# A change to a kernel

A Trainium2 kernel in raw Bass for eight cores. Each change is traced through the code before it is run; then its result is given, and at the end why.

## The inputs

From the reference program:

~~~python
kernel_name = 'mk_seq_preln_d1_jaxref_2048_250bc4'
def setup_inputs(seed: int = 0):
    np.random.seed(seed)
    _w = jnp.asarray
    def _L0_attn_setup():
        import jax, jax.numpy as jnp
        import numpy as np
        N_HEADS = 16
        N_KV_HEADS = 4
        HEAD_DIM = 128
        D_MODEL = 2048
        SINK = 4
        WINDOW = 256
        B, T = (2, 2048)
        def _sink_window_mask(t: int) -> jnp.ndarray:
            pos = jnp.arange(t)
            q = pos[:, None]
            k = pos[None, :]
            return (k <= q) & ((k < SINK) | (k >= q - WINDOW + 1))
        def _masked_softmax(scores: jnp.ndarray, mask: jnp.ndarray) -> jnp.ndarray:
            floor = jnp.finfo(scores.dtype).min
            ms = jnp.where(mask, scores, floor)
            row_max = jnp.max(ms, axis=-1, keepdims=True)
            row_max = jnp.where(jnp.isfinite(row_max), row_max, jnp.zeros_like(row_max))
            ex = jnp.exp(ms - row_max) * mask.astype(scores.dtype)
            denom = jnp.maximum(jnp.sum(ex, axis=-1, keepdims=True), 1e-09)
            return ex / denom
        key = jax.random.key(seed)
        k0, k1, k2, k3, k4 = jax.random.split(key, 5)
        s = 1.0 / np.sqrt(D_MODEL)
        return {'x': jax.random.normal(k0, (B, T, D_MODEL), dtype=jnp.float32), 'wq': jax.random.normal(k1, (N_HEADS * HEAD_DIM, D_MODEL), dtype=jnp.float32) * s, 'wk': jax.random.normal(k2, (N_KV_HEADS * HEAD_DIM, D_MODEL), dtype=jnp.float32) * s, 'wv': jax.random.normal(k3, (N_KV_HEADS * HEAD_DIM, D_MODEL), dtype=jnp.float32) * s, 'wo': jax.random.normal(k4, (D_MODEL, N_HEADS * HEAD_DIM), dtype=jnp.float32) * s}
    _L0_attn_in = _L0_attn_setup()
    def _L0_ffn_setup():
        import jax, jax.numpy as jnp
        import numpy as np
        HIDDEN = 2048
        INTER = 5632
        B, S = (2, 2048)
        def _ternary(key, shape):
            return jax.random.randint(key, shape, -1, 2).astype(jnp.float32)
        key = jax.random.key(seed)
        ks = jax.random.split(key, 7)
        x = jax.random.normal(ks[0], (B, S, HIDDEN), dtype=jnp.float32)
        gate_w = _ternary(ks[1], (INTER, HIDDEN))
        up_w = _ternary(ks[2], (INTER, HIDDEN))
        down_w = _ternary(ks[3], (HIDDEN, INTER))
        gate_s = jax.random.uniform(ks[4], (INTER,), minval=0.01, maxval=0.1, dtype=jnp.float32)
        up_s = jax.random.uniform(ks[5], (INTER,), minval=0.01, maxval=0.1, dtype=jnp.float32)
        down_s = jax.random.uniform(ks[6], (HIDDEN,), minval=0.01, maxval=0.1, dtype=jnp.float32)
        return {'x': x, 'gate_w': gate_w, 'up_w': up_w, 'down_w': down_w, 'gate_s': gate_s, 'up_s': up_s, 'down_s': down_s}
    _L0_ffn_in = _L0_ffn_setup()
    _d = {
        "L0_attn_x": _L0_attn_in["x"],
        "L0_attn_wq": _L0_attn_in["wq"],
        "L0_attn_wk": _L0_attn_in["wk"],
        "L0_attn_wv": _L0_attn_in["wv"],
        "L0_attn_wo": _L0_attn_in["wo"],
        "L0_ffn_gate_w": _L0_ffn_in["gate_w"],
        "L0_ffn_up_w": _L0_ffn_in["up_w"],
        "L0_ffn_down_w": _L0_ffn_in["down_w"],
        "L0_ffn_gate_s": _L0_ffn_in["gate_s"],
        "L0_ffn_up_s": _L0_ffn_in["up_s"],
        "L0_ffn_down_s": _L0_ffn_in["down_s"],
    }
    _x0 = _d["L0_attn_x"]
    _d["L0_attn_x"] = jax.random.normal(jax.random.fold_in(jax.random.key(seed), 1), (4, 4096, 2048), dtype=_x0.dtype)
    del _x0
    return _d
~~~

## The kernel

This version passes the check below. Parts that the changes do not touch are left out, as marked.

~~~python
import contextlib
import math
import ml_dtypes
import numpy as np
import concourse.bass as bass
import concourse.mybir as mybir
from concourse.bass_utils import run_bass_kernel_spmd
F32 = mybir.dt.float32
BF16 = mybir.dt.bfloat16
AF = mybir.ActivationFunctionType
ALU = mybir.AluOpType
AX = mybir.AxisListType
D = 2048
DC = 16
NH = 16
NKV = 4
HD = 128
INTER = 5632
IC = 44
TOK = 2048
NT = 16
HALO = 256
SINK = 4
BUF_T = HALO + TOK + SINK
NBT = 19
BT_PAD = 2320
NQI = 16
SPAN = 1024
NSPAN = 2
# ... lines 30 to 32 left out
EPS = 1e-5
def _make_mask(core):
    h = core % 2
    base = h * TOK
# ... lines 37 to 49 left out
    for qi in range(NQI):
        for j in range(SINK):
            if h == 0 and (128 * qi) <= (HALO + j) < (128 * qi + 384):
                continue
# ... lines 54 to 56 left out
def _prep_lhsT(w, oc):
    return np.ascontiguousarray(w.reshape(oc, 128, DC, 128).transpose(0, 3, 2, 1))
def _prep_wvt(wv):
    return np.ascontiguousarray(
        np.ascontiguousarray(wv.T).reshape(DC, 128, 512).transpose(1, 0, 2))
# ... lines 62 to 67 left out
UNITS = NQI * NKV
def _rows(b):
    return SINK if b == NB - 1 else 128
def build_nc():
    nc = bass.Bass("TRN2", target_bir_lowering=False)
    dxo = nc.dram_tensor("xo", [TOK, D], F32, kind="ExternalInput").ap()
    dxh = nc.dram_tensor("xh", [HALO, D], F32, kind="ExternalInput").ap()
    dxs = nc.dram_tensor("xs", [SINK, D], F32, kind="ExternalInput").ap()
    dmask = nc.dram_tensor("mask", [NQI, 128, SC_N], F32, kind="ExternalInput").ap()
    dwqt = nc.dram_tensor("wqt", [16, 128, DC, 128], F32, kind="ExternalInput").ap()
    dwkt = nc.dram_tensor("wkt", [4, 128, DC, 128], F32, kind="ExternalInput").ap()
    dwvt = nc.dram_tensor("wvt", [128, DC, 512], F32, kind="ExternalInput").ap()
    dwot = nc.dram_tensor("wot", [4, 128, 16, 512], F32, kind="ExternalInput").ap()
    dgt = nc.dram_tensor("gt", [IC, 128, DC, 128], F32, kind="ExternalInput").ap()
    dut = nc.dram_tensor("ut", [IC, 128, DC, 128], F32, kind="ExternalInput").ap()
    ddnt = nc.dram_tensor("dnt", [4, 11, 128, 4, 512], F32, kind="ExternalInput").ap()
    dgs = nc.dram_tensor("gsc", [128, IC], F32, kind="ExternalInput").ap()
    dus = nc.dram_tensor("usc", [128, IC], F32, kind="ExternalInput").ap()
    ddsb = nc.dram_tensor("dsb", [128, D], F32, kind="ExternalInput").ap()
# ... lines 87 to 93 stand in the diff
        assert off + SB_BASE + size <= 229376, (name, off + size)
        return nc.alloc_sbuf_tensor_at(name, shape, dtype,
                                       offset=off + SB_BASE).ap()
    idf = sb("idf", 0, [128, 128], F32)
    stats = sb("stats", 512, [128, 24], F32)
# ... lines 99 to 112 stand in the diff
    xnst = [sb(f"xnst_{i}", 129664 + 8192 * i, [128, D], F32)
            for i in range(2)]
    wkt_sb = sb("wkt_sb", 146048, [128, 4, DC, 128], BF16)
    wvt_sb = sb("wvt_sb", 162432, [128, DC, 512], BF16)
    wqb = [sb(f"wqb_{i}", 178816 + 4096 * i, [128, DC, 128], BF16)
           for i in range(2)]
    wot_sb = [sb(f"wot{g}", off, [128, 16, 512], BF16)
              for g, off in enumerate((178816, 140800, 157184, 195200))]
    exb = [sb(f"ex_{i}", 69696 + 800 * i, [128, 392], BF16)
           for i in range(4)]
    prb = [sb(f"pr_{i}", 198336 + 1568 * i, [128, 392], F32)
           for i in range(4)]
    ptb = [sb(f"pt_{i}", 204608 + 4096 * i, [128, 4, 4, 128], BF16)
           for i in range(2)]
# ... lines 127 to 155 stand in the diff
    def a_src(b):
        if b < 2:
            return dxh[128 * b:128 * b + 128]
        if b < 18:
            return dxo[128 * (b - 2):128 * (b - 2) + 128]
        return dxs
    def kgroup(g):
# ... lines 163 to 179 stand in the diff
    st_neg = [stats[:, 8 + i:9 + i] for i in range(4)]
# ... lines 181 to 190 stand in the diff
    c_ld = sem("c_ld")
    wk_ld, wv_ld = sem("wk_ld"), sem("wv_ld")
    x_ld = [sem(f"x_ld{i}") for i in range(3)]
    sum_done, sq_done, stat_done = sem("sum_done"), sem("sq_done"), sem("stat_done")
    sd_done, rs_done, xn_done = sem("sd_done"), sem("rs_done"), sem("xn_done")
    tp_done, xt_act, xt_dve = sem("tp_done"), sem("xt_act"), sem("xt_dve")
    vp_done, v_done = sem("vp_done"), sem("v_done")
    kp_done, k_done = sem("kp_done"), sem("k_done")
    wq_ld = [sem(f"wq_ld{i}") for i in range(2)]
    qp_done, q_done = sem("qp_done"), sem("q_done")
    wo_ld = [sem(f"wo_ld{i}") for i in range(4)]
    mk_ld = [sem(f"mk_ld{i}") for i in range(2)]
    sc_done, mask_done, max_done = sem("sc_done"), sem("mask_done"), sem("max_done")
# ... lines 204 to 224 stand in the diff
        e.dma_start(out=gs_sb, in_=dgs).then_inc(c_ld, 16)
        e.dma_start(out=us_sb, in_=dus).then_inc(c_ld, 16)
        for b in range(NB):
            if b >= 3:
                e.wait_ge(xn_done, b - 2)
            e.dma_start(out=xbuf[b % 3][0:_rows(b), :],
                        in_=a_src(b)).then_inc(x_ld[b % 3], 16)
        for qi in range(NQI):
            if qi < 2:
                e.wait_ge(qp_done, 64)
# ... lines 235 to 301 stand in the diff
        e.dma_start(out=wvt_sb, in_=dwvt, max_dma_last_dim=8192).then_inc(wv_ld, 16)
        for hc in range(16):
            if hc < 2:
                e.wait_ge(xn_done, 18)
            else:
                e.wait_ge(qp_done, 4 * (hc - 1))
            e.dma_start(out=wqb[hc % 2], in_=dwqt[hc],
                        max_dma_last_dim=8192).then_inc(wq_ld[hc % 2], 16)
        e.wait_ge(qp_done, 64)
        e.dma_start(out=wot_sb[0], in_=dwot[0],
                    max_dma_last_dim=8192).then_inc(wo_ld[0], 16)
        for g in range(1, 4):
            if g == 1:
                e.wait_ge(sc_done, 4 * UNITS)
            if g == 3:
# ... lines 317 to 341 stand in the diff
            if s <= NB + 1:
                b = s - 2
                rw = _rows(b)
                e.wait_ge(xn_done, b + 1)
                for hf in range(4):
                    if b >= 1:
                        e.wait_ge(xt_dve if hf % 2 else xt_act, 2 * (b - 1) + hf // 2 + 1)
                    for c in range(4):
                        o = 128 * (4 * hf + c)
                        ins = e.transpose(out=ph(4 + hf)[:, 128 * c:128 * c + rw],
                                          in_=xnst[b % 2][0:rw, o:o + 128],
                                          identity=idf[0:rw, 0:rw])
                    ins.then_inc(tp_done, 1)
            if s < 3:
                continue
# ... lines 357 to 364 left out
            for dc in range(DC):
                ins = e.matmul(ph(b % 2)[0:rw, :],
                               lhsT=xnT[:, dc, 128 * b:128 * b + rw],
                               rhs=wvt_sb[:, dc, :],
                               start=(dc == 0), stop=(dc == DC - 1))
            ins.then_inc(vp_done, 1)
            if b % 4 == 3 or b == NB - 1:
# ... lines 372 to 375 left out
                for hc in range(4):
                    if 4 * g + hc >= 2:
                        e.wait_ge(k_done, 4 * g + hc - 1)
                    for dc in range(DC):
                        ins = e.matmul(ph(2 + hc % 2)[:, 0:ng],
                                       lhsT=wkt_sb[:, hc, dc, :],
                                       rhs=xnT[:, dc, g0:g0 + ng],
                                       start=(dc == 0), stop=(dc == DC - 1))
                    ins.then_inc(kp_done, 1)
        for hc in range(16):
            e.wait_ge(wq_ld[hc % 2], 16 * (hc // 2 + 1))
            for g in range(4):
# ... lines 388 to 390 left out
                for dc in range(DC):
                    ins = e.matmul(ph(4 + n % 2), lhsT=wqb[hc % 2][:, dc, :],
                                   rhs=xnT[:, dc, HALO + 512 * g:HALO + 512 * g + 512],
                                   start=(dc == 0), stop=(dc == DC - 1))
                ins.then_inc(qp_done, 1)
        def p_transposes(u, j):
            n = 4 * u + j
            e.wait_ge(pr_done, n + 1)
            if n >= 2:
                e.wait_ge(pt_done, 2 * (n - 1))
            for s in range(3):
                e.transpose(out=ph(6 + j % 2)[:, 128 * s:128 * s + 128],
                            in_=prb[j][:, 128 * s:128 * s + 128], identity=idf)
            e.transpose(out=ph(6 + j % 2)[0:4, 384:512], in_=prb[j][:, 384:SC_N],
                        identity=idf).then_inc(ptp_done, 1)
        def p_times_v(u):
            qi, kv = divmod(u, NKV)
            bank = ph(4 + u % 2)
# ... lines 409 to 414 left out
            e.matmul(bank, lhsT=vtm[0:4, 18, kv, :], rhs=ptb[u % 2][0:4, 3, :, :],
                     start=False, stop=True).then_inc(pv_done, 1)
# ... lines 417 to 419 left out
        for u in range(UNITS):
            qi, kv = divmod(u, NKV)
            for j in range(4):
                if u:
                    p_transposes(u - 1, j)
                    e.wait_ge(ex_done, 4 * (u - 1) + j + 1)
                q = qall[:, 4 * kv + j, 128 * qi:128 * qi + 128]
                e.matmul(ph(j)[:, 0:384], lhsT=q, rhs=kfm[:, kv, 128 * qi:128 * qi + 384],
                         start=True, stop=True)
                e.matmul(ph(j)[:, 384:SC_N], lhsT=q, rhs=kfm[:, kv, 2304:2308],
                         start=True, stop=True).then_inc(sc_done, 1)
            if u:
                p_times_v(u - 1)
# ... lines 433 to 513 stand in the diff
            if s < NB:
                e.wait_ge(x_ld[s % 3], 16 * (s // 3 + 1))
                e.reduce_sum(st1(s, 0), xbuf[s % 3][0:_rows(s), :], AX.X,
                             negate=True).then_inc(sum_done, 1)
            if 1 <= s <= NB:
                b = s - 1
                nm, sq, mn, m2, ve, var, sd, rs = (st1(b, i) for i in range(8))
                nb = var
                e.wait_ge(sum_done, b + 1)
                e.tensor_scalar_mul(mn, nm, 1.0 / D).then_inc(stat_done, 1)
                e.wait_ge(sq_done, b + 1)
                e.tensor_scalar(ve, sq, 1.0 / D, EPS, ALU.mult, ALU.add).then_inc(stat_done, 1)
# ... lines 526 to 530 left out
                e.reciprocal(rs, sd).then_inc(rs_done, 1)
# ... lines 532 to 536 left out
                e.tensor_scalar(xnst[b % 2][0:_rows(b), :], xbuf[b % 3][0:_rows(b), :],
                                rs, nb, ALU.mult, ALU.add).then_inc(xn_done, 1)
            if s >= 2:
                b = s - 2
                for hf in (1, 3):
                    e.wait_ge(tp_done, 4 * b + hf + 1)
                    view = ph(4 + hf).rearrange("p (c q) -> p c q", c=4)[:, :, 0:_rows(b)]
                    e.tensor_copy(xnT[:, 4 * hf:4 * hf + 4, 128 * b:128 * b + _rows(b)],
                                  view).then_inc(xt_dve, 1)
        for n in range(64):
            hc, g = divmod(n, 4)
            e.wait_ge(qp_done, n + 1)
            e.tensor_scalar_mul(qall[:, hc, 512 * g:512 * g + 512], ph(4 + n % 2),
                                QSCALE).then_inc(q_done, 1)
        for u in range(UNITS):
            qi = u // NKV
            for j in range(4):
# ... lines 554 to 557 left out
                e.tensor_add(ph(j)[:, 0:SC_N], ph(j)[:, 0:SC_N],
                             mkb[qi % 2]).then_inc(mask_done, 1)
                e.wait_ge(mask_done, n + 1)
                e.reduce_max(st_neg[j], ph(j)[:, 0:SC_N], AX.X,
                             negate=True).then_inc(max_done, 1)
            for j in range(4):
                n = 4 * u + j
                e.wait_ge(ex_done, n + 1)
                e.tensor_scalar_max(st_den[j], st_sum[j], 1e-9).then_inc(nrm_done, 1)
                e.wait_ge(nrm_done, 2 * n + 1)
                e.reciprocal(st_rec[j], st_den[j]).then_inc(nrm_done, 1)
                e.wait_ge(nrm_done, 2 * n + 2)
                if u:
# ... lines 571 to 636 stand in the diff
            e.wait_ge(vp_done, b + 1)
            e.copy(vtm[0:_rows(b), b, :, :],
                   ph(b % 2)[0:_rows(b), :].rearrange("p (k h) -> p k h", k=NKV)
                   ).then_inc(v_done, 1)
            if b % 4 == 3 or b == NB - 1:
                g0, ng = kgroup(b // 4)
                for hc in range(4):
                    e.wait_ge(kp_done, 4 * (b // 4) + hc + 1)
                    e.copy(kfm[:, hc, g0:g0 + ng],
                           ph(2 + hc % 2)[:, 0:ng]).then_inc(k_done, 1)
        for s in range(NB + 3):
            if s < NB:
# ... lines 649 to 653 left out
                e.activation(ajunk[0:_rows(s), :], xbuf[s % 3][0:_rows(s), :], AF.Square,
                             accum_out=st1(s, 1)).then_inc(sq_done, 1)
            if 1 <= s <= NB:
                b = s - 1
                e.wait_ge(stat_done, 4 * b + 4)
                e.activation(st1(b, 6), st1(b, 5), AF.Sqrt).then_inc(sd_done, 1)
            if 2 <= s <= NB + 1:
                b = s - 2
                for hf in (0, 2):
                    e.wait_ge(tp_done, 4 * b + hf + 1)
                    view = ph(4 + hf).rearrange("p (c q) -> p c q", c=4)[:, :, 0:_rows(b)]
                    e.copy(xnT[:, 4 * hf:4 * hf + 4, 128 * b:128 * b + _rows(b)],
# ... lines 666 to 668 left out
        def pt_out(u, j):
            n = 4 * u + j
            bank = ph(6 + j % 2)
            if u >= 2:
                e.wait_ge(pv_done, u - 1)
            e.wait_ge(ptp_done, n + 1)
            e.copy(ptb[u % 2][:, 0:3, j, :],
                   bank[:, 0:384].rearrange("p (s q) -> p s q", s=3)).then_inc(pt_done, 1)
            e.copy(ptb[u % 2][0:4, 3, j, :], bank[0:4, 384:512]).then_inc(pt_done, 1)
        def ao_out(u):
            qi, kv = divmod(u, NKV)
            e.wait_ge(pv_done, u + 1)
            e.copy(aoall[:, 4 * kv:4 * kv + 4, 128 * qi:128 * qi + 128],
                   ph(4 + u % 2).rearrange("p (j q) -> p j q", j=4)).then_inc(ao_done, 1)
        for u in range(UNITS):
# ... lines 684 to 686 left out
            for j in range(4):
                n = 4 * u + j
                e.wait_ge(max_done, n + 1)
                if u:
                    e.wait_ge(pr_done, n - 3)
                e.activation(exb[j][:, 0:SC_N], ph(j)[:, 0:SC_N], AF.Exp, bias=st_neg[j],
                             accum_out=st_sum[j]).then_inc(ex_done, 1)
            if u:
                ao_out(u - 1)
# ... lines 696 to 770 stand in the diff
        blk.scalar(scalar)
        blk.sync(sync)
        blk.gpsimd(gpsimd)
    stack.close()
    return nc
_NC_CACHE = None
def kernel(L0_attn_x, L0_attn_wq, L0_attn_wk, L0_attn_wv, L0_attn_wo,
# ... lines 778 to 791 left out
    shared = {
# ... lines 793 to 796 left out
        "gt": _prep_lhsT(gw, IC),
        "ut": _prep_lhsT(uw, IC),
        "dnt": _prep_dnt(dw),
        "gsc": np.ascontiguousarray(gs.reshape(IC, 128).T),
        "usc": np.ascontiguousarray(us.reshape(IC, 128).T),
        "dsb": np.ascontiguousarray(np.broadcast_to(ds, (128, D))),
        "ide": np.eye(128, dtype=np.float32),
        "cst": np.ascontiguousarray(np.broadcast_to(
            np.array([1.0 / D, EPS, -1.0, 0.0], np.float32), (128, 4))),
    }
    in_maps = []
    for core in range(8):
        s, h = core // 2, core % 2
        m = dict(shared)
        m["xo"] = np.ascontiguousarray(x[s, h * TOK:(h + 1) * TOK])
        m["xh"] = np.ascontiguousarray(
            x[s, 1792:2048] if h == 1 else x[s, 0:HALO])
        m["xs"] = np.ascontiguousarray(x[s, 0:SINK])
        m["mask"] = _make_mask(core)
        in_maps.append(m)
    if _NC_CACHE is None:
        _NC_CACHE = build_nc()
    res = run_bass_kernel_spmd(_NC_CACHE, in_maps, core_ids=list(range(8)))
    out = np.empty((4, 4096, D), dtype=np.float32)
    for core in range(8):
        s, h = core // 2, core % 2
        out[s, h * TOK:(h + 1) * TOK] = res.results[core]["out"]
    return out
~~~

## The check

Each version is built for the chip and then run in the instruction-level simulator with its race detector on. The run must end, and the outputs must be finite and agree with the reference within bounds. A version can fail by a data race, a semaphore race, a deadlock, NaN or inf, wrong values, a read of memory that it has not written, or a refusal by the build. The simulator fills memory that was never written with NaN and refuses most reads of bytes that still belong to an earlier tile.

## Change 1, to the kernel above

~~~diff
--- before.py
+++ after.py
@@ -87,7 +87,8 @@
     dide = nc.dram_tensor("ide", [128, 128], F32, kind="ExternalInput").ap()
     dcst = nc.dram_tensor("cst", [128, 4], F32, kind="ExternalInput").ap()
     dout = nc.dram_tensor("out", [TOK, D], F32, kind="ExternalOutput").ap()
-    dx1 = nc.dram_tensor("x1spill", [TOK, D], BF16, kind="Internal").ap()
+    dx1 = nc.dram_tensor("x1spill", [TOK, D], F32, kind="Internal").ap()
+    dxn2 = nc.dram_tensor("xn2spill", [8, 128, D], BF16, kind="Internal").ap()
     SB_BASE = 16512
     def sb(name, off, shape, dtype):
         size = int(np.prod(shape[1:])) * (4 if dtype == F32 else 2)
@@ -99,14 +100,14 @@
     gs_sb = sb("gs_sb", 608, [128, IC], F32)
     us_sb = sb("us_sb", 800, [128, IC], F32)
     cst_sb = sb("cst_sb", 992, [128, 4], F32)
-    xnT = sb("xnT", 1024, [128, DC, BT_PAD], BF16)
+    xnT = sb("xnT", 1024, [128, DC, BUF_T], BF16)
+    idb = sb("idb", 74880, [128, 128], BF16)
+    bnst = sb("bnst", 75136, [128, 4, 6], F32)
     aoall = sb("aoall", 1024, [128, NH, TOK], BF16)
-    xbuf2 = [sb(f"xb2_{i}", 66560 + 4096 * i, [128, 1024], F32)
-             for i in range(2)]
     h_a = sb("h_a", 1024, [128, 36, SPAN], BF16)
     kfm = sb("kfm", 75264, [128, NKV, BT_PAD], BF16)
     vtm = sb("vtm", 93824, [128, NBT, NKV, HD], BF16)
-    x1_sb = sb("x1", 75264, [128, NT, D], BF16)
+    x1b = [sb(f"x1_{i}", 75264 + 8192 * i, [128, D], F32) for i in range(3)]
     qall = sb("qall", 113280, [128, NH, TOK], BF16)
     xbuf = [sb(f"xb_{i}", off, [128, D], F32)
             for i, off in enumerate((113280, 121472, 178816))]
@@ -127,29 +128,21 @@
     mkb = [sb(f"mk_{i}", 66560 + 1568 * i, [128, SC_N], F32)
            for i in range(2)]
     h_b = sb("h_b", 140800, [128, 8, SPAN], BF16)
-    xn2T = sb("xn2T", 157184, [128, DC, SPAN], BF16)
-    dsb_sb = sb("dsb_sb", 157184, [128, D], F32)
-    gub = [sb(f"gub_{i}", 189952 + 4096 * i, [128, DC, 128], BF16)
-           for i in range(4)]
-    dnb = [sb(f"dnb_{i}", off, [128, 4, 512], BF16)
-           for i, off in enumerate((189952, 194048, 206336))]
-    dnf = [sb(f"dnf_{i}", off, [128, D], F32)
-           for i, off in enumerate((165376, 177664))]
-    gf = [[sb(f"gf_{s}{j}", 75264 + 32768 * s + 8192 * j, [128, D], F32)
-           for j in range(2)] for s in range(2)]
-    x1r = [[sb(f"x1r_{s}{j}", 75264 + 32768 * s + 4096 * j,
-               [128, 4, 512], BF16) for j in range(2)]
-           for s in range(2)]
-    osb = [sb(f"osb_{i}", 198144 + 4096 * i, [128, 512], F32)
-           for i in range(2)]
-    xnst2 = sb("xnst2", 206336, [128, 1024], F32)
-    lnjunk = sb("lnjunk", 173568, [128, 1024], F32)
+    xn2T = sb("xn2T", 99840, [128, 8, DC, 128], BF16)
+    xn2 = [sb(f"xn2_{i}", 132608 + 4096 * i, [128, D], BF16) for i in range(2)]
+    xn2s = [sb(f"xn2s_{i}", 66560 + 4096 * i, [128, D], BF16) for i in range(2)]
+    wring = [sb(f"wr_{i}", off, [128, D], BF16) for i, off in enumerate(
+        [173568] + [157184 + 4096 * k for k in range(4)] + [178816 + 4096 * k for k in range(4)])]
+    dsb_sb = sb("dsb_sb", 83456, [128, D], F32)
+    silub = [sb(f"silu_{i}", 195200 + 2048 * i, [128, 512], F32) for i in range(2)]
+    x1r = [sb(f"x1r_{i}", 199296 + 2048 * i, [128, 512], F32) for i in range(4)]
+    osb = [sb(f"osb_{i}", 132608 + 2048 * i, [128, 512], F32) for i in range(4)]
     ajunk = sb("ajunk", 187008, [128, D], F32)
-    silub = sb("silub", 210432, [128, 512], F32)
     pbt = [nc.alloc_psum_tensor(f"pb{i}", [128, 1024], F32).ap()
            for i in range(4)]
     def ph(i):
         return pbt[i // 2][:, 512 * (i % 2):512 * (i % 2) + 512]
+    tps = pbt[3].bitcast(BF16)
     nc.const_aps.register(F32, 1.0 / D, cst_sb[:, 0:1])
     nc.const_aps.register(F32, EPS, cst_sb[:, 1:2])
     nc.const_aps.register(F32, -1.0, cst_sb[:, 2:3])
@@ -163,17 +156,25 @@
         return 512 * g, min(512, BUF_T - 512 * g)
     def h_ap(i):
         return h_a[:, i, :] if i < 36 else h_b[:, i - 36, :]
-    def dn_slot(ci):
-        if ci % 2:
-            return 1
-        return 0 if (ci // 2) % 2 == 0 else 2
-    def wait_dn_used(e, sp, ci):
-        if ci % 11 == 10:
-            e.wait_ge(dp_done, 32 * sp + 8 * (ci // 11 + 1))
+    NW = 2 * IC + 44
+    NSLOT = len(wring)
+    def w_source(n):
+        m = n % NW
+        if m >= 2 * IC:
+            ci = m - 2 * IC
+            return ddnt[ci // 11, ci % 11].rearrange("p k h -> p (k h)")
+        return (dut if m % 2 else dgt)[m // 2].rearrange("p c h -> p (c h)")
+    def wait_w_loaded(e, n):
+        e.wait_ge(w_ld[n % NSLOT], 16 * (n // NSLOT + 1))
+    def wait_w_used(e, n):
+        sp, m = divmod(n, NW)
+        if m < 2 * IC:
+            e.wait_ge(up_done if m % 2 else gp_done, 2 * IC * sp + 2 * (m // 2 + 1))
+        elif (m - 2 * IC) % 11 == 10:
+            e.wait_ge(dp_done, 32 * sp + 8 * ((m - 2 * IC) // 11 + 1))
         else:
+            ci = m - 2 * IC
             e.wait_ge(d_used, 40 * sp + ci - ci // 11 + 1)
-    def ln2_slot(sp, ci):
-        return (ci - 4) // 4 if sp == 0 and 4 <= ci < 36 and ci % 4 == 0 else None
     def st1(b, i):
         o = 8 * (b % 2) + i
         return stats[0:_rows(b), o:o + 1]
@@ -181,10 +182,9 @@
     st_sum = [stats[:, 12 + i:13 + i] for i in range(4)]
     st_den = [stats[:, 16 + i:17 + i] for i in range(4)]
     st_rec = [stats[:, 20 + i:21 + i] for i in range(4)]
-    w_nm, w_sq, w_sq2, w_sqt, w_mn, w_m2, w_sd, w_ve = (
-        stats[:, 16 + i:17 + i] for i in range(8))
-    f_rs = [stats[:, 2 * t:2 * t + 1] for t in range(8)]
-    f_nb = [stats[:, 2 * t + 1:2 * t + 2] for t in range(8)]
+    l2_mv = [stats[:, 8 * i:8 * i + 2] for i in range(2)]
+    l2_sd, l2_rs, l2_nb = ([stats[:, 8 * i + k:8 * i + k + 1] for i in range(2)]
+                           for k in (2, 3, 4))
     stack = contextlib.ExitStack()
     def sem(name):
         return stack.enter_context(nc.semaphore(name))
@@ -204,21 +204,20 @@
     ex_done, nrm_done, pr_done = sem("ex_done"), sem("nrm_done"), sem("pr_done")
     ptp_done, pt_done = sem("ptp_done"), sem("pt_done")
     pv_done, ao_done = sem("pv_done"), sem("ao_done")
-    x2_ld = [sem(f"x2_ld{i}") for i in range(2)]
-    op_done, x1_done, spilled = sem("op_done"), sem("x1_done"), sem("spilled")
-    l2_sum, l2_chain, l2_rs, l2_fin = sem("l2_sum"), sem("l2_chain"), sem("l2_rs"), sem("l2_fin")
-    xn2_done, tp2_done, xt2_done = sem("xn2_done"), sem("tp2_done"), sem("xt2_done")
-    g_ld = [sem(f"g_ld{i}") for i in range(2)]
-    g_cast, u_ld = sem("g_cast"), [sem(f"u_ld{i}") for i in range(2)]
+    id_done = sem("id_done")
+    x2_ld = [sem(f"x2_ld{i}") for i in range(3)]
+    op_done, x1_done, x1_st = sem("op_done"), sem("x1_done"), [sem(f"x1_st{i}") for i in range(3)]
+    bn_done, mv_done, sd2_done = sem("bn_done"), sem("mv_done"), sem("sd2_done")
+    rs2_done, nb2_done, xn2_done = sem("rs2_done"), sem("nb2_done"), sem("xn2_done")
+    tp2_done, xt2_done = sem("tp2_done"), sem("xt2_done")
+    xn2_st, xn2_ld = [sem(f"xn2_st{i}") for i in range(2)], sem("xn2_ld")
+    w_ld = [sem(f"w_ld{i}") for i in range(NSLOT)]
     gp_done, up_done = sem("gp_done"), sem("up_done")
     silu_done, h_done = sem("silu_done"), sem("h_done")
-    ds_ld = sem("ds_ld")
-    dc_ld = [sem(f"dc_ld{i}") for i in range(2)]
-    df_ld = [sem(f"df_ld{i}") for i in range(2)]
-    d_cast, d_used = sem("d_cast"), sem("d_used")
-    xr_ld = [sem(f"xr_ld{i}") for i in range(2)]
+    ds_ld, d_used = sem("ds_ld"), sem("d_used")
+    xr_ld = [sem(f"xr_ld{i}") for i in range(4)]
     dp_done, om_done, oa_done = sem("dp_done"), sem("om_done"), sem("oa_done")
-    out_st = [sem(f"out_st{i}") for i in range(2)]
+    out_st = [sem(f"out_st{i}") for i in range(4)]
     def sync(e):
         e.dma_start(out=cst_sb, in_=dcst).then_inc(c_ld, 16)
         e.dma_start(out=idf, in_=dide).then_inc(c_ld, 16)
@@ -235,67 +234,58 @@
             else:
                 e.wait_ge(mask_done, 16 * (qi - 1))
             e.dma_start(out=mkb[qi % 2], in_=dmask[qi]).then_inc(mk_ld[qi % 2], 16)
+        def x1_store(t):
+            e.wait_ge(x1_done, 4 * (t + 1))
+            e.dma_start(out=dx1[128 * t:128 * t + 128, :],
+                        in_=x1b[t % 3]).then_inc(x1_st[t % 3], 16)
+        def xn2_store(t):
+            e.wait_ge(xt2_done, t + 1)
+            e.dma_start(out=dxn2[t - 8], in_=xn2s[t % 2]).then_inc(xn2_st[t % 2], 16)
         for t in range(NT):
-            for half in range(2):
-                if t == 0:
-                    e.wait_ge(pr_done, 4 * UNITS)
-                else:
-                    e.wait_ge(x1_done, 4 * (t - 1) + 2 * half + 2)
-                e.dma_start(out=xbuf2[half],
-                            in_=dxo[128 * t:128 * t + 128,
-                                    1024 * half:1024 * half + 1024]
-                            ).then_inc(x2_ld[half], 16)
-            if t >= 1 and (t - 1) % 8 < 4:
-                e.wait_ge(x1_done, 4 * t)
-                e.dma_start(out=dx1[128 * (t - 1):128 * t, :],
-                            in_=x1_sb[:, t - 1, :]).then_inc(spilled, 16)
+            if t == 0:
+                e.wait_ge(pv_done, UNITS)
+                e.wait_ge(pr_done, 4 * UNITS)
+            if t >= 3:
+                e.wait_ge(xn2_done, t - 2)
+                e.wait_ge(x1_st[t % 3], 16 * (t // 3))
+            e.dma_start(out=x1b[t % 3],
+                        in_=dxo[128 * t:128 * t + 128, :]).then_inc(x2_ld[t % 3], 16)
+            if t >= 1:
+                x1_store(t - 1)
+            if t >= 10:
+                xn2_store(t - 2)
+        x1_store(NT - 1)
+        xn2_store(NT - 2)
+        xn2_store(NT - 1)
+        e.wait_ge(xn2_done, NT)
+        e.wait_ge(x1_st[1], 16 * 5)
+        e.dma_start(out=dsb_sb, in_=ddsb).then_inc(ds_ld, 16)
+        e.wait_ge(x1_st[0], 16 * 6)
+        e.wait_ge(x1_st[2], 16 * 5)
+        def out_tile(n):
+            dmg, t = (n // 8) % 4, 8 * (n // 32) + n % 8
+            return slice(128 * t, 128 * t + 128), slice(512 * dmg, 512 * dmg + 512)
+        def x1_reload(n):
+            rows, cols = out_tile(n)
+            e.dma_start(out=x1r[n % 4], in_=dx1[rows, cols]).then_inc(xr_ld[n % 4], 16)
+        for n in range(4):
+            x1_reload(n)
         for sp in range(NSPAN):
-            for i in range(IC):
-                if i < 2:
-                    e.wait_ge(xn2_done, 16 * (sp + 1))
-                    e.wait_ge(spilled, 64 * NSPAN)
-                else:
-                    e.wait_ge(g_cast, IC * sp + i - 1)
-                e.dma_start(out=gf[sp][i % 2],
-                            in_=dgt[i].rearrange("p c h -> p (c h)")
-                            ).then_inc(g_ld[i % 2], 16)
-            e.wait_ge(up_done, 2 * IC * (sp + 1))
-            e.dma_start(out=dsb_sb, in_=ddsb).then_inc(ds_ld, 16)
-            def dn_load(ci):
-                fsl = (ci // 2) % 2
-                if ci >= 4:
-                    e.wait_ge(d_cast, 22 * sp + ci // 2 - 1)
-                e.dma_start(out=dnf[fsl],
-                            in_=ddnt[ci // 11, ci % 11].rearrange("p k h -> p (k h)")
-                            ).then_inc(df_ld[fsl], 16)
-            def x1_reload(d):
-                if d < 2:
-                    e.wait_ge(g_cast, IC * (sp + 1))
-                else:
-                    e.wait_ge(oa_done, 32 * sp + 8 * (d - 1))
-                for tt in range(4):
-                    e.dma_start(out=x1r[sp][d % 2][:, tt, :],
-                                in_=dx1[128 * (8 * sp + tt):128 * (8 * sp + tt) + 128,
-                                        512 * d:512 * d + 512]
-                                ).then_inc(xr_ld[d % 2], 16)
-            dn_load(1)
-            x1_reload(0)
-            for ci in range(44):
-                dmg, i4 = divmod(ci, 11)
-                if i4 == 5 and dmg < 3:
-                    x1_reload(dmg + 1)
-                if ci + 2 < 44 and ci % 2:
-                    dn_load(ci + 2)
-                if i4 == 10:
-                    for tt in range(8):
-                        n = 32 * sp + 8 * dmg + tt
-                        t = 8 * sp + tt
-                        e.wait_ge(oa_done, n + 1)
-                        e.dma_start(out=dout[128 * t:128 * t + 128,
-                                             512 * dmg:512 * dmg + 512],
-                                    in_=osb[tt % 2]).then_inc(out_st[tt % 2], 16)
-        e.wait_ge(out_st[0], 16 * 32)
-        e.wait_ge(out_st[1], 16 * 32)
+            if sp == 0:
+                e.wait_ge(up_done, 2 * IC)
+                e.wait_ge(xn2_st[0], 16 * 4)
+                e.wait_ge(xn2_st[1], 16 * 4)
+                for tt in range(8):
+                    e.dma_start(out=xn2T[:, tt, :, :].rearrange("p c q -> p (c q)"),
+                                in_=dxn2[tt]).then_inc(xn2_ld, 16)
+            for n in range(32 * sp, 32 * sp + 32):
+                rows, cols = out_tile(n)
+                e.wait_ge(oa_done, n + 1)
+                e.dma_start(out=dout[rows, cols], in_=osb[n % 4]).then_inc(out_st[n % 4], 16)
+                if n + 4 < 64:
+                    x1_reload(n + 4)
+        for k in range(4):
+            e.wait_ge(out_st[k], 16 * 16)
     def gpsimd(e):
         e.dma_start(out=wkt_sb, in_=dwkt.rearrange("h p c i -> p h c i"),
                     max_dma_last_dim=8192).then_inc(wk_ld, 16)
@@ -317,25 +307,13 @@
                 e.wait_ge(pv_done, UNITS)
             e.dma_start(out=wot_sb[g], in_=dwot[g],
                         max_dma_last_dim=8192).then_inc(wo_ld[g], 16)
-        for sp in range(NSPAN):
-            for i in range(IC):
-                if i >= 2:
-                    e.wait_ge(up_done, 2 * IC * sp + 2 * (i - 1))
-                elif sp == 0:
-                    e.wait_ge(op_done, 64)
-                else:
-                    e.wait_ge(out_st[i % 2], 16 * 16)
-                e.dma_start(out=gub[2 + i % 2], in_=dut[i],
-                            max_dma_last_dim=8192).then_inc(u_ld[i % 2], 16)
-            for ci in range(0, 44, 2):
-                if ci == 0:
-                    e.wait_ge(gp_done, 2 * IC * (sp + 1))
-                elif ci == 2:
-                    e.wait_ge(tp2_done, 32 * (sp + 1))
-                else:
-                    wait_dn_used(e, sp, ci - 4)
-                e.dma_start(out=dnb[dn_slot(ci)], in_=ddnt[ci // 11, ci % 11],
-                            max_dma_last_dim=8192).then_inc(dc_ld[(ci // 2) % 2], 16)
+        for n in range(NSPAN * NW):
+            if n == 1:
+                e.wait_ge(op_done, 64)
+            if n >= NSLOT:
+                wait_w_used(e, n - NSLOT)
+            e.dma_start(out=wring[n % NSLOT], in_=w_source(n),
+                        max_dma_last_dim=8192).then_inc(w_ld[n % NSLOT], 16)
     def tensor(e):
         e.wait_ge(c_ld, 64)
         for s in range(2, NB + 3):
@@ -433,81 +411,91 @@
         for j in range(4):
             p_transposes(UNITS - 1, j)
         p_times_v(UNITS - 1)
+        def xn2_transposes(t):
+            e.wait_ge(xn2_done, t + 1)
+            if t:
+                e.wait_ge(xt2_done, t)
+            for c in range(DC):
+                ins = e.transpose(out=tps[:, 128 * c:128 * c + 128],
+                                  in_=xn2[t % 2][:, 128 * c:128 * c + 128], identity=idb)
+            ins.then_inc(tp2_done, 1)
         e.wait_ge(ex_done, 4 * UNITS)
         e.wait_ge(ao_done, UNITS)
+        e.wait_ge(id_done, 1)
         for t in range(NT):
             for g in range(4):
+                n = 4 * t + g
                 if t == 0:
                     e.wait_ge(wo_ld[g], 16)
-                if t >= 2:
-                    e.wait_ge(x1_done, 4 * (t - 2) + g + 1)
+                if n >= 6:
+                    e.wait_ge(x1_done, n - 5)
                 for hh in range(NH):
-                    ins = e.matmul(ph(4 * (t % 2) + g),
-                                   lhsT=aoall[:, hh, 128 * t:128 * t + 128],
+                    ins = e.matmul(ph(n % 6), lhsT=aoall[:, hh, 128 * t:128 * t + 128],
                                    rhs=wot_sb[g][:, hh, :],
                                    start=(hh == 0), stop=(hh == NH - 1))
                 ins.then_inc(op_done, 1)
+                if g == 2 and t:
+                    xn2_transposes(t - 1)
         for sp in range(NSPAN):
-            if sp == 0:
-                e.wait_ge(x1_done, 4 * NT)
-            else:
-                e.wait_ge(om_done, 32)
-            for n in range(16 * sp, 16 * sp + 16):
-                e.wait_ge(xn2_done, n + 1)
-                for sub in range(2):
-                    if n - 16 * sp >= 2:
-                        e.wait_ge(xt2_done, 2 * (n - 2) + sub + 1)
-                    for c in range(4):
-                        o = 128 * (4 * sub + c)
-                        ins = e.transpose(out=ph(4 + 2 * (n % 2) + sub)[:, 128 * c:128 * c + 128],
-                                          in_=xnst2[:, o:o + 128], identity=idf)
-                    ins.then_inc(tp2_done, 1)
             for i in range(IC):
                 gu = 2 * IC * sp + 2 * i
-                for grp in range(2):
+                w = NW * sp + 2 * i
+                def gate(grp):
                     if grp == 0:
-                        e.wait_ge(g_cast, IC * sp + i + 1)
-                    if i == 0:
-                        e.wait_ge(xt2_done, 32 * sp + 16 * (grp + 1))
-                    if i == 1:
-                        e.wait_ge(xt2_done, 32 * (sp + 1))
+                        wait_w_loaded(e, w)
                     if i >= 2:
                         e.wait_ge(silu_done, gu - 4 + grp + 1)
-                    cols = slice(512 * grp, 512 * grp + 512)
+                    elif sp:
+                        e.wait_ge(om_done, 28 if i == 0 else 32)
+                    elif i == 0:
+                        e.wait_ge(x1_done, 4 * NT)
+                        e.wait_ge(xt2_done, 4 * (grp + 1))
                     for dc in range(DC):
-                        ins = e.matmul(ph(4 * (i % 2) + grp), lhsT=gub[i % 2][:, dc, :],
-                                       rhs=xn2T[:, dc, cols],
+                        ins = e.matmul(ph(4 * (i % 2) + grp),
+                                       lhsT=wring[w % NSLOT][:, 128 * dc:128 * dc + 128],
+                                       rhs=xn2T[:, 4 * grp:4 * grp + 4, dc, :],
                                        start=(dc == 0), stop=(dc == DC - 1))
                     ins.then_inc(gp_done, 1)
+                def up(grp):
                     if grp == 0:
-                        e.wait_ge(u_ld[i % 2], 16 * (22 * sp + i // 2 + 1))
+                        wait_w_loaded(e, w + 1)
                     if i >= 2:
                         e.wait_ge(h_done, gu - 4 + grp + 1)
                     for dc in range(DC):
-                        ins = e.matmul(ph(4 * (i % 2) + 2 + grp), lhsT=gub[2 + i % 2][:, dc, :],
-                                       rhs=xn2T[:, dc, cols],
+                        ins = e.matmul(ph(4 * (i % 2) + 2 + grp),
+                                       lhsT=wring[(w + 1) % NSLOT][:, 128 * dc:128 * dc + 128],
+                                       rhs=xn2T[:, 4 * grp:4 * grp + 4, dc, :],
                                        start=(dc == 0), stop=(dc == DC - 1))
                     ins.then_inc(up_done, 1)
+                if sp and i == 0:
+                    e.wait_ge(xn2_ld, 16 * 8)
+                if sp == 0 and i == 1:
+                    e.wait_ge(xt2_done, NT)
+                gate(0)
+                gate(1)
+                if sp == 0 and i == 0:
+                    xn2_transposes(NT - 1)
+                up(0)
+                up(1)
             e.wait_ge(silu_done, 2 * IC * (sp + 1))
-            e.wait_ge(h_done, 2 * IC * (sp + 1))
             for ci in range(44):
                 dmg, i4 = divmod(ci, 11)
-                if ci % 2:
-                    e.wait_ge(d_cast, 22 * sp + ci // 2 + 1)
-                else:
-                    e.wait_ge(dc_ld[(ci // 2) % 2], 16 * (11 * sp + ci // 4 + 1))
-                for k in range(4):
-                    i = 4 * i4 + k
-                    for tt in range(8):
-                        if i == 0 and dmg:
-                            e.wait_ge(om_done, 32 * sp + 8 * (dmg - 1) + tt + 1)
+                w = NW * sp + 2 * IC + ci
+                wait_w_loaded(e, w)
+                if i4 == 10 or ci == 0:
+                    e.wait_ge(h_done, 2 * IC * (sp + 1))
+                for tt in range(8):
+                    if i4 == 0 and dmg:
+                        e.wait_ge(om_done, 32 * sp + 8 * (dmg - 1) + tt + 1)
+                    for k in range(4):
+                        i = 4 * i4 + k
                         ins = e.matmul(ph(tt), lhsT=h_ap(i)[:, 128 * tt:128 * tt + 128],
-                                       rhs=dnb[dn_slot(ci)][:, k, :],
+                                       rhs=wring[w % NSLOT][:, 512 * k:512 * k + 512],
                                        start=(i == 0), stop=(i == IC - 1))
-                        if i == IC - 1:
-                            ins.then_inc(dp_done, 1)
-                        elif k == 3 and tt == 7:
-                            ins.then_inc(d_used, 1)
+                    if i4 == 10:
+                        ins.then_inc(dp_done, 1)
+                    elif tt == 7:
+                        ins.then_inc(d_used, 1)
     def vector(e):
         e.wait_ge(c_ld, 64)
         for s in range(NB + 2):
@@ -571,66 +559,50 @@
                     e.wait_ge(ptp_done, n - 3)
                 e.tensor_scalar_mul(prb[j][:, 0:SC_N], exb[j][:, 0:SC_N],
                                     st_rec[j]).then_inc(pr_done, 1)
-        def ln2_sum(t):
-            e.wait_ge(x1_done, 4 * (t + 1))
-            if t:
-                e.wait_ge(l2_fin, t)
-            e.reduce_sum(w_nm, x1_sb[:, t, :], AX.X, negate=True).then_inc(l2_sum, 1)
-        def ln2_rs(t):
-            e.wait_ge(l2_chain, 8 * (t + 1))
-            e.reciprocal(f_rs[t % 8], w_sd).then_inc(l2_rs, 1)
         for t in range(NT):
+            e.wait_ge(x2_ld[t % 3], 16 * (t // 3 + 1))
             for g in range(4):
-                e.wait_ge(op_done, 4 * t + g + 1)
-                if g % 2 == 0:
-                    e.wait_ge(x2_ld[g // 2], 16 * (t + 1))
-                e.tensor_add(x1_sb[:, t, 512 * g:512 * g + 512], ph(4 * (t % 2) + g),
-                             xbuf2[g // 2][:, 512 * (g % 2):512 * (g % 2) + 512]
-                             ).then_inc(x1_done, 1)
-            if t < 8:
-                ln2_sum(t)
-                ln2_rs(t)
+                n = 4 * t + g
+                xs = x1b[t % 3][:, 512 * g:512 * g + 512]
+                e.wait_ge(op_done, n + 1)
+                e.tensor_add(xs, ph(n % 6), xs).then_inc(x1_done, 1)
+                e.wait_ge(x1_done, n + 1)
+                e.bn_stats(bnst[:, g, :], xs).then_inc(bn_done, 1)
+            e.wait_ge(bn_done, 4 * (t + 1))
+            e.bn_aggr(l2_mv[t % 2], bnst.rearrange("p g s -> p (g s)")).then_inc(mv_done, 1)
+            e.wait_ge(sd2_done, t + 1)
+            e.reciprocal(l2_rs[t % 2], l2_sd[t % 2]).then_inc(rs2_done, 1)
+            e.wait_ge(rs2_done, t + 1)
+            e.tensor_scalar(l2_nb[t % 2], l2_mv[t % 2][:, 0:1], l2_rs[t % 2], -1.0,
+                            ALU.mult, ALU.mult).then_inc(nb2_done, 1)
         for sp in range(NSPAN):
-            for n in range(16 * sp, 16 * sp + 16):
-                tt, hh = divmod(n - 16 * sp, 2)
-                for sub in range(2):
-                    dc0 = 8 * hh + 4 * sub
-                    e.wait_ge(tp2_done, 2 * n + sub + 1)
-                    if n == 16 and sub == 0:
-                        e.wait_ge(d_cast, 22)
-                    e.tensor_copy(xn2T[:, dc0:dc0 + 4, 128 * tt:128 * tt + 128],
-                                  ph(4 + 2 * hh + sub).rearrange("p (c q) -> p c q", c=4)
-                                  ).then_inc(xt2_done, 1)
             for i in range(IC):
                 for grp in range(2):
                     n = 2 * IC * sp + 2 * i + grp
                     e.wait_ge(silu_done, n + 1)
                     e.wait_ge(up_done, n + 1)
+                    if n == 64:
+                        e.wait_ge(xn2_st[0], 16 * 4)
+                        e.wait_ge(xn2_st[1], 16 * 4)
                     e.scalar_tensor_tensor(h_ap(i)[:, 512 * grp:512 * grp + 512],
                                            ph(4 * (i % 2) + 2 + grp), us_sb[:, i:i + 1],
-                                           silub, ALU.mult, ALU.mult).then_inc(h_done, 1)
-            e.wait_ge(ds_ld, 16 * (sp + 1))
-            for ci in range(44):
-                dmg, i4 = divmod(ci, 11)
-                if (tt := ln2_slot(sp, ci)) is not None:
-                    ln2_sum(8 + tt)
-                    ln2_rs(8 + tt)
-                if i4 < 10:
-                    continue
-                for tt in range(8):
-                    n = 32 * sp + 8 * dmg + tt
-                    t = 8 * sp + tt
-                    e.wait_ge(dp_done, n + 1)
-                    if n >= 2:
-                        e.wait_ge(out_st[tt % 2], 16 * (n // 2))
-                    e.tensor_mul(osb[tt % 2], ph(tt),
-                                 dsb_sb[:, 512 * dmg:512 * dmg + 512]).then_inc(om_done, 1)
-                    e.wait_ge(om_done, n + 1)
-                    if tt == 0:
-                        e.wait_ge(xr_ld[dmg % 2], 64 * (2 * sp + dmg // 2 + 1))
-                    xsrc = (x1r[sp][dmg % 2][:, tt, :] if tt < 4 else
-                            x1_sb[:, t, 512 * dmg:512 * dmg + 512])
-                    e.tensor_add(osb[tt % 2], osb[tt % 2], xsrc).then_inc(oa_done, 1)
+                                           silub[n % 2], ALU.mult, ALU.mult).then_inc(h_done, 1)
+            e.wait_ge(ds_ld, 16)
+            def add_residual(n):
+                e.wait_ge(xr_ld[n % 4], 16 * (n // 4 + 1))
+                e.wait_ge(om_done, n + 1)
+                e.tensor_add(osb[n % 4], osb[n % 4], x1r[n % 4]).then_inc(oa_done, 1)
+            for n in range(32 * sp, 32 * sp + 32):
+                dmg = (n // 8) % 4
+                e.wait_ge(dp_done, n + 1)
+                if n >= 4:
+                    e.wait_ge(out_st[n % 4], 16 * (n // 4))
+                e.tensor_mul(osb[n % 4], ph(n % 8),
+                             dsb_sb[:, 512 * dmg:512 * dmg + 512]).then_inc(om_done, 1)
+                if n % 8:
+                    add_residual(n - 1)
+                if n % 8 == 7:
+                    add_residual(n)
     def scalar(e):
         e.wait_ge(c_ld, 64)
         def project_out(b):
@@ -696,75 +668,40 @@
         for j in range(4):
             pt_out(UNITS - 1, j)
         ao_out(UNITS - 1)
-        def ln2_stats(t):
-            c0 = 8 * t
-            e.wait_ge(x1_done, 4 * (t + 1))
+        def xn2_apply(t):
+            e.wait_ge(mv_done, t + 1)
+            e.activation(l2_sd[t % 2], l2_mv[t % 2][:, 1:2], AF.Sqrt,
+                         bias=EPS).then_inc(sd2_done, 1)
+            e.wait_ge(nb2_done, t + 1)
+            if t >= 2:
+                e.wait_ge(tp2_done, t - 1)
+            e.activation(xn2[t % 2], x1b[t % 3], AF.Identity, bias=l2_nb[t % 2],
+                         scale=l2_rs[t % 2]).then_inc(xn2_done, 1)
+        def xn2_out(t):
+            e.wait_ge(tp2_done, t + 1)
+            if t < 8:
+                dst = xn2T[:, t, :, :].rearrange("p c q -> p (c q)")
+            else:
+                dst = xn2s[t % 2]
+                if t >= 10:
+                    e.wait_ge(xn2_st[t % 2], 16 * ((t - 8) // 2))
+            e.copy(dst, tps).then_inc(xt2_done, 1)
+        e.copy(idb, idf).then_inc(id_done, 1)
+        for t in range(NT):
+            xn2_apply(t)
             if t:
-                e.wait_ge(l2_fin, t)
-            e.activation(lnjunk, x1_sb[:, t, 0:1024], AF.Square,
-                         accum_out=w_sq).then_inc(l2_chain, 1)
-            e.wait_ge(l2_chain, c0 + 1)
-            e.activation(lnjunk, x1_sb[:, t, 1024:2048], AF.Square,
-                         accum_out=w_sq2).then_inc(l2_chain, 1)
-            e.wait_ge(l2_sum, t + 1)
-            e.activation(w_mn, w_nm, AF.Identity, scale=1.0 / D).then_inc(l2_chain, 1)
-            e.wait_ge(l2_chain, c0 + 2)
-            e.activation(w_sqt, w_sq, AF.Identity, bias=w_sq2).then_inc(l2_chain, 1)
-            e.wait_ge(l2_chain, c0 + 3)
-            e.activation(w_m2, w_mn, AF.Square).then_inc(l2_chain, 1)
-            e.wait_ge(l2_chain, c0 + 4)
-            e.activation(w_ve, w_sqt, AF.Identity, scale=1.0 / D, bias=EPS).then_inc(l2_chain, 1)
-            e.wait_ge(l2_chain, c0 + 6)
-            e.activation(w_sq, w_m2, AF.Identity, scale=-1.0, bias=w_ve).then_inc(l2_chain, 1)
-            e.wait_ge(l2_chain, c0 + 7)
-            e.activation(w_sd, w_sq, AF.Sqrt).then_inc(l2_chain, 1)
-            e.wait_ge(l2_rs, t + 1)
-            e.activation(f_nb[t % 8], w_mn, AF.Identity,
-                         scale=f_rs[t % 8]).then_inc(l2_fin, 1)
-        for t in range(8):
-            ln2_stats(t)
+                xn2_out(t - 1)
         for sp in range(NSPAN):
-            if sp == 0:
-                e.wait_ge(op_done, 64)
-            else:
-                e.wait_ge(dp_done, 32)
-            for n in range(16 * sp, 16 * sp + 16):
-                tt, hh = divmod(n - 16 * sp, 2)
-                e.wait_ge(l2_fin, 8 * sp + tt + 1)
-                if n:
-                    e.wait_ge(tp2_done, 2 * n)
-                e.activation(xnst2, x1_sb[:, 8 * sp + tt, 1024 * hh:1024 * hh + 1024],
-                             AF.Identity, bias=f_nb[tt], scale=f_rs[tt]).then_inc(xn2_done, 1)
-            def gate_cast(i):
-                e.wait_ge(g_ld[i % 2], 16 * (22 * sp + i // 2 + 1))
-                if i >= 2:
-                    e.wait_ge(gp_done, 2 * IC * sp + 2 * (i - 1))
-                e.copy(gub[i % 2].rearrange("p c h -> p (c h)"),
-                       gf[sp][i % 2]).then_inc(g_cast, 1)
-            gate_cast(0)
             for i in range(IC):
-                if i + 1 < IC:
-                    gate_cast(i + 1)
                 for grp in range(2):
                     n = 2 * IC * sp + 2 * i + grp
+                    if n == 2:
+                        xn2_out(NT - 1)
                     e.wait_ge(gp_done, n + 1)
-                    if n:
-                        e.wait_ge(h_done, n)
-                    e.activation(silub, ph(4 * (i % 2) + grp), AF.Silu,
+                    if n >= 2:
+                        e.wait_ge(h_done, n - 1)
+                    e.activation(silub[n % 2], ph(4 * (i % 2) + grp), AF.Silu,
                                  scale=gs_sb[:, i:i + 1]).then_inc(silu_done, 1)
-            def down_cast(ci):
-                e.wait_ge(df_ld[(ci // 2) % 2], 16 * (11 * sp + ci // 4 + 1))
-                if ci >= 3:
-                    wait_dn_used(e, sp, ci - 2)
-                elif ci == 1:
-                    e.wait_ge(gp_done, 2 * IC * (sp + 1))
-                e.copy(dnb[1].rearrange("p k h -> p (k h)"),
-                       dnf[(ci // 2) % 2]).then_inc(d_cast, 1)
-            for ci in range(44):
-                if ci + 1 < 44 and (ci + 1) % 2:
-                    down_cast(ci + 1)
-                if (tt := ln2_slot(sp, ci)) is not None:
-                    ln2_stats(8 + tt)
     with nc.Block() as blk:
         blk.tensor(tensor)
         blk.vector(vector)
~~~

### Trace

1. Hunks in order.
 - DRAM: `dx1` becomes F32; `dxn2` [8,128,2048] BF16 is new.
 - SBUF: `xnT` shrinks to 2308 columns; new `idb`, `bnst`, `x1b`×3, `xn2`, `xn2s`, `wring`×9; `xn2T`, `dsb_sb`, `silub`×2, `x1r`×4, `osb`×4 are placed anew; `xbuf2`, `x1_sb`, `gub`, `dnb`, `dnf`, `gf`, `xnst2`, `lnjunk` go.
 - PSUM: `tps` is a BF16 view of banks 6 and 7.
 - Helpers: `w_source`, `wait_w_loaded`, `wait_w_used` (NW=132, NSLOT=9); LN2 stat columns are renamed.
 - Semaphores: a new set replaces the l2/g/u/dc/df sets.
 - sync: x1 load, store and reload, xn2 spill and fill, output.
 - gpsimd: a single weight ring.
 - tensor: output projection on banks 0-5, bf16 transposes, gate/up, down.
 - vector: bn_stats LN2, h, residual.
 - scalar: normalise, evacuate, Silu.

2. Bytes. `xnT` ends at 1024+16·2308·2 = 74880; `idb` ends at 75136; `bnst` ends at 75232, below `kfm` at 75264. `x1b` ends at 99840, `xn2T` at 132608, `xn2` at 140800, where `h_b` runs to 157184. Ring slots 1-4 fill 157184-173568, slot 0 ends at 177664, slots 5-8 fill 178816-195200. `silub` ends at 199296 and `x1r` at 207488. The ceiling is 212864, so space holds. The highest xnT column used is 2304+4 = 2308, exactly the new width.

3. Does the first `x1b` load overwrite live kfm/vtm? `e.wait_ge(pv_done, UNITS)` follows the last P·V, and matmuls complete in program order per the Trainium skill's TensorE page, so score reads of kfm have finished too. `xn2T` and `xn2` lie over vtm/qall; their first scalar write is behind `mv_done`, which is behind op_done, which PE issues after every score.

4. x1b rotation. Load t=3 waits xn2_done≥1 (normalise of tile 0) and x1_st[0]≥16 (store of tile 0, issued in trip t=1). Load t=15 waits xn2_done≥13 (tiles 0..12) and x1_st[0]≥80, which is five stores: tiles 0,3,6,9,12. bn_stats readers come before mv_done, which is before xn2_done. Final waits 6, 5 and 5 stores match slots 0, 2 and 1, so reloads from `dx1` follow complete writes.

5. Projection banks. Tile n waits `x1_done, n - 5`: n=6 needs 1, the add that frees bank 0; n=63 needs 58, tile 57, and 57%6 = 63%6 = 3. Banks 0-3 and 4-5 left attention behind ex_done and ao_done. Banks 6-7 left it behind scalar's pt_out copies, which precede the last ao_out in ScalarE's FIFO.

6. Can the four engines wedge in LN2? At PE trip t, tiles 4t..4t+2 need at most x1_done 4t-3. Then transposes(t-1) need xn2_done≥t and xt2_done≥t-1. Scalar order is apply(t-1), out(t-2), apply(t), out(t-1). apply(t-1) needs mv_done t, and tile 4(t-1)+3 was already issued; out(t-2) needs tp2_done t-1 from PE trip t-1. apply(t) needs tile 4t+3, which PE issues without awaiting out(t-1). No cycle. For the last tile, transposes(15) follow gate(0), gate(1) of i=0; scalar runs xn2_out(15) before silu n=2, having done n=0,1 on those gates; PE then waits xt2_done 16 before i=1. It closes.

7. Same-engine hazards on VectorE. Add then bn_stats is closed by `e.wait_ge(x1_done, n + 1)`; bn_aggr by bn_done; reciprocal by sd2_done; nb by rs2_done. Is `l2_mv` read safely? sd2_done t+1 came from a Sqrt that waited on mv_done. Reuse of column l2_rs at t+2 waits sd2_done t+3, whose Sqrt stands after out(t); that waited tp2_done t+1, and the transposes waited for apply(t). Ordered. bnst is overwritten only after sd2_done.

8. New operands. bn_stats takes 512 fp32 columns into 6; four groups give the 24 that bn_aggr reads. The fp32 variance plus EPS through Sqrt and reciprocal equals the old formula, and nb = mean·rs·(-1). A bf16 transpose writes bf16, 256 bytes at an aligned even offset; 16 of them fill 4096 bytes, and none crosses a bank. The Trainium skill's PSUM page has transposes write the input dtype uncast, and lets ScalarE read any dtype; the copy reads 2048 elements, under 4K. `idb` is written by scalar, with `id_done` awaited by PE. Whether `bitcast` on this AP doubles the column count is for the builder; the slices assume it does.

9. xn2s slots. out(10) waits xn2_st[0]≥16 (store 8), out(15) waits xn2_st[1]≥48 (stores 9,11,13). Store 13 is issued in sync trip 15, before the blocked xn2_store(15). h_a rows 32-35 lie exactly on xn2s (66560 = 1024+32·2048); `if n == 64` waits both at 64, four stores each. Covered.

10. Weight ring. Load n=0 (173568, qall tail) sits behind pv_done; n=1 waits op_done 64, freeing wot0 and wot2. n=9 waits slot 0 used: gp_done≥2. n=97 waits m=88, ci=0: d_used≥1, raised at tt==7. For m=98, ci=10: dp_done≥8. For span 1, ci=43: dp_done≥32+32 = 64. d_used totals 40 per span. One load per slot is in flight, so each w_ld level has a single meaning; the total is at most 30·16 = 480.

11. Gate/up. Span 0, i=0 waits x1_done 64 and xt2_done 4, then 8; banks 0-3 are free. i=1 takes 4-7 after xt2_done 16. i=2 waits silu_done 1 and h_done 1. Span 1, i=0 waits om_done 28 (banks 0-3 emptied), i=1 waits 32. Silub reuse waits h_done n-1, the reader of n-2. The rhs [128,4,128] into 512 columns has the shape of the P·V matmul's.

12. Refill of xn2T. Is it still being read? `e.wait_ge(up_done, 2 * IC)` follows all span-0 reads; span 1 waits xn2_ld 128, the full total of eight DMAs, so sharing one semaphore does no harm.

13. Down. ci=0 waits silu_done and h_done 88·(sp+1), emptying all banks; each tt accumulates in its own bank. Span-1 h writes follow dp_done 32 in vector order, after PE's reads. osb n waits store n-4, whose oa_done came from add_residual in the preceding trip or trip n%8==7; no stall forms. x1r[n%4] reloads after oa_done n+1. Each out_st ends at 256. `dsb_sb` takes x1b[1] after xn2_done 16 and x1_st[1]≥80.

14. Weighing. Every traced reuse has a closing wait, counts match at both ends, and no wait cycle shows. The riskiest new access is the two-bank bf16 `tps`, written by PE and read by scalar; `e.wait_ge(xt2_done, t)` and `e.wait_ge(tp2_done, t + 1)` close it. What remains is the builder's acceptance of the bitcast and bn calls. The forecast is a pass.

Verdict before the run: it passes the check (chance of passing: 82 in 100).

### Result

The version passed the check. It also gave the right result on a Trainium2 chip.

## Why change 1 passed

A near version failed with a data race:

~~~text
RaceCondition: Single-core race (core 0)
WRITE(h_a_52) without proper synchronization with prior op READ(xn2s_0_88) that updates xn2_st0 to 64, but this WRITE only waited on xn2_st0 >= 48. The prior op is SDMA packets on HWDGE queue of SP (qSPDynamicHW) engines 0,1,2,3,4,5,6,7,8,9,10,11,12,13,14,15 (#77 on engine 0).
Prior Instruction I-23103 :  SP DMACopy out=[dt.bfloat16@xn2spill_set+1572864:[[2048, 128], [1, 2048]]] in=[dt.bfloat16@xn2s_0_88_set:[[2048, 128], [1, 2048]]] queue=qSPDynamicHW mode=Copy oob_is_err=True cce_op=AluOpType.bypass single_packet=False ant_dge_precooked=True  update:S[xn2_st0]+=16
[cut]
~~~

From that version to this one:

~~~diff
--- before.py
+++ after.py
@@ -582,4 +582,7 @@
                     e.wait_ge(silu_done, n + 1)
                     e.wait_ge(up_done, n + 1)
+                    if n == 64:
+                        e.wait_ge(xn2_st[0], 16 * 4)
+                        e.wait_ge(xn2_st[1], 16 * 4)
                     e.scalar_tensor_tensor(h_ap(i)[:, 512 * grp:512 * grp + 512],
                                            ph(4 * (i % 2) + 2 + grp), us_sb[:, i:i + 1],
~~~

The place most likely to break is the overlap of `xn2s` with `h_a`. `xn2s` slot i starts at 66560 + 4096·i and holds 4096 bytes, and 66560 = 1024 + 32·2048, so the two slots are `h_a` rows 32 to 35. VectorE writes row 32 first at n = 64 (i = 32, grp = 0), while the last reader of those bytes before it is the SP queue's store `e.dma_start(out=dxn2[t - 8], in_=xn2s[t % 2])`.

Each slot is stored four times (tiles 8, 10, 12, 14 and 9, 11, 13, 15), so 64 on `xn2_st[0]` and on `xn2_st[1]` means the last store has finished reading. The lines under `if n == 64:` wait for exactly that, and rows 33 to 35 follow on the same engine.

Without them the near version's write had seen `xn2_st0` only at 48, through scalar's `e.wait_ge(xn2_st[t % 2], 16 * ((t - 8) // 2))` for tile 14. The message names the pair: the write of `h_a` against the read of `xn2s_0` that raises the count to 64, at `xn2spill` offset 1572864 = 6·128·2048, which is tile 14. The rule comes from the message, and agrees with the Trainium skill's DMA page: a DMA's full semaphore count tells that it is done, and a lower count does not.

The trace in hindsight. Step 9 decided it: it found the rows shared by `xn2s` and `h_a`, and the four stores per slot that make 64 the right count. No step's conclusion is false; step 13 is only loose in its words "the preceding trip", since the residual add for tile n-4 is issued in trip n-3, or in trip n-4 itself when (n-4) % 8 is 7. The pass settles the doubts left in steps 8 and 14: the builder accepts the `bitcast` view, `bn_stats` and `bn_aggr`, and the values agree; the chip run also gave the right result. Until then step 8's `bitcast` shape was an assumption, stated as such.

To carry over. When a new staging buffer is laid over rows of a larger tensor, find the first write to those rows and check that it waits for the full count of the last DMA that reads the buffer, on every slot.
